# A change to a kernel

A Trainium2 kernel in Tile for eight cores. Each change is traced through the code before it is run; then its result is given, and at the end why.

## The inputs

From the reference program:

~~~python
kernel_name = 'mk_conv_preact_d2_conv_nchw64_e1c7c7'
def setup_float32(seed: int = 0):
    np.random.seed(seed)
    _w = jnp.asarray
    def _rec_inputs():
        import jax
        import jax.numpy as jnp
        _gk = jax.random.key(0)
        x = -0.0006537 + 1.001 * jax.random.normal(jax.random.fold_in(_gk, 1), (4, 64, 96, 96), jnp.float32)
        return x
    x = _rec_inputs()
    def _L0_conv_setup():
        import jax, jax.numpy as jnp
        import numpy as np
        key = jax.random.key(0)
        ks = jax.random.split(key, 10)
        B, C, H, W = (4, 64, 96, 96)
        C8 = C // 8
        R = C // 16
        s = 0.05
        return {'x': jax.random.normal(ks[0], (B, C, H, W), dtype=jnp.float32), 'wq': jax.random.normal(ks[1], (C8, C), dtype=jnp.float32) * s, 'bq': jnp.zeros((C8,), dtype=jnp.float32), 'wk': jax.random.normal(ks[2], (C8, C), dtype=jnp.float32) * s, 'bk': jnp.zeros((C8,), dtype=jnp.float32), 'wv': jax.random.normal(ks[3], (C, C), dtype=jnp.float32) * s, 'bv': jnp.zeros((C,), dtype=jnp.float32), 'ca_w1': jax.random.normal(ks[4], (R, C), dtype=jnp.float32) * s, 'ca_w2': jax.random.normal(ks[5], (C, R), dtype=jnp.float32) * s}
    _L0_conv_all = _L0_conv_setup()
    _L0_conv_in = {k: v for k, v in _L0_conv_all.items() if k in ('wq', 'bq', 'wk', 'bk', 'wv', 'bv', 'ca_w1', 'ca_w2', )}
    del _L0_conv_all
    def _L1_conv_setup():
        import jax, jax.numpy as jnp
        import numpy as np
        key = jax.random.key(0)
        ks = jax.random.split(key, 5)
        B, C_in, C_out, H, W, k = (16, 64, 64, 256, 256, 16)
        scale = 1.0 / (C_in * C_out)
        return {'u': jax.random.normal(ks[0], (B, C_in, H, W), dtype=jnp.float32), 'W_pos_re': scale * jax.random.normal(ks[1], (C_in, C_out, k, k), dtype=jnp.float32), 'W_pos_im': scale * jax.random.normal(ks[2], (C_in, C_out, k, k), dtype=jnp.float32), 'W_neg_re': scale * jax.random.normal(ks[3], (C_in, C_out, k, k), dtype=jnp.float32), 'W_neg_im': scale * jax.random.normal(ks[4], (C_in, C_out, k, k), dtype=jnp.float32)}
    _L1_conv_all = _L1_conv_setup()
    _L1_conv_in = {k: v for k, v in _L1_conv_all.items() if k in ('W_pos_re', 'W_pos_im', 'W_neg_re', 'W_neg_im', )}
    del _L1_conv_all
    return {
        "x": x,
        "L0_conv_wq": _L0_conv_in["wq"],
        "L0_conv_bq": _L0_conv_in["bq"],
        "L0_conv_wk": _L0_conv_in["wk"],
        "L0_conv_bk": _L0_conv_in["bk"],
        "L0_conv_wv": _L0_conv_in["wv"],
        "L0_conv_bv": _L0_conv_in["bv"],
        "L0_conv_ca_w1": _L0_conv_in["ca_w1"],
        "L0_conv_ca_w2": _L0_conv_in["ca_w2"],
        "L1_conv_W_pos_re": _L1_conv_in["W_pos_re"],
        "L1_conv_W_pos_im": _L1_conv_in["W_pos_im"],
        "L1_conv_W_neg_re": _L1_conv_in["W_neg_re"],
        "L1_conv_W_neg_im": _L1_conv_in["W_neg_im"],
    }
def setup_inputs():
    return {k: jnp.asarray(v).astype(jnp.bfloat16) for k, v in setup_float32(0).items()}
~~~

## The kernel

This version passes the check below. Lines that stand in the diff are not repeated here, as marked.

~~~python
import numpy as np
import ml_dtypes
import concourse.bass as bass
from concourse import mybir
from concourse.kernels.custom_comms import mesh
AF = mybir.ActivationFunctionType
OP = mybir.AluOpType
AX = mybir.AxisListType
ET = mybir.EngineType
BF = mybir.dt.bfloat16
F32 = mybir.dt.float32
I32 = mybir.dt.int32
G8 = [list(range(8))]
NPIX = 9216
ROWS = 1152
EPS = 1e-5
def input_shard_spec():
    ax = ("core_a", "core_b", "hbm")
    return {k: (None, None, ax, None) for k in ("L1_conv_W_pos_re", "L1_conv_W_pos_im", "L1_conv_W_neg_re", "L1_conv_W_neg_im")}
def _tables():
    m = np.arange(64)
    pn, khl, kw = m // 32, (m // 16) % 2, m % 16
    j = np.arange(8)
    kh = 2 * j[:, None] + khl[None, :] + 80 * pn[None, :]
    pos = np.arange(ROWS)
    F = np.zeros((8, 128, 9, 8, 2, 64), np.float32)
    G = np.zeros((8, 2, 32, 2, 8, ROWS), np.float32)
    cw = np.where(kw == 0, 1.0, 2.0) / 96.0
    for r in range(8):
        P = r * ROWS + pos
        h, w = P // 96, P % 96
        n = (kh[:, :, None] * h + kw[None, :, None] * w) % 96
        th = 2 * np.pi * n / 96.0
        c, s = np.cos(th), np.sin(th)
        F[r, :, :, :, 0, :] = (c / 96.0).transpose(2, 0, 1).reshape(9, 128, 8, 64).transpose(1, 0, 2, 3)
        F[r, :, :, :, 1, :] = (-s / 96.0).transpose(2, 0, 1).reshape(9, 128, 8, 64).transpose(1, 0, 2, 3)
        gc = (c * cw[None, :, None]).transpose(1, 0, 2).reshape(32, 2, 8, ROWS)
        gs = (-s * cw[None, :, None]).transpose(1, 0, 2).reshape(32, 2, 8, ROWS)
        G[r, :, :, 0] = gc.transpose(1, 0, 2, 3)
        G[r, :, :, 1] = gs.transpose(1, 0, 2, 3)
    F = F.reshape(8, 128, 9 * 1024).astype(ml_dtypes.bfloat16)
    G = G.reshape(8, 128, 8 * ROWS).astype(ml_dtypes.bfloat16)
    p = np.arange(128)
    gm = 0.25 * (((p[:, None] % 64) // 2) == ((p[None, :] % 64) // 2))
    fold = ((p[:, None] % 64) == (p[None, :] % 64)).astype(np.float32)
    cst = np.concatenate([gm, 0.5 * fold, fold / NPIX, fold], axis=1).astype(np.float32)
    cb = np.zeros((8, 128, 256), np.float32)
    cb[:, :, 0:128] = np.eye(128)
    cb[0, :, 128] = 96.0
    return F, G, cst, cb.astype(ml_dtypes.bfloat16)
class Kern:
    def __init__(self, tc, ins, outs, pools):
        self.tc, self.nc, self.ins, self.out = tc, tc.nc, ins, outs[0]
        self.cp, self.xp, self.kp, self.sp, self.smp, self.attp, self.ep, self.accp, self.sidep = pools
        self.final = False
    def side(self, dt=F32):
        n = 512 if dt == F32 else 1024
# ... lines 58 to 103 stand in the diff
        F, G, cst, cb = _tables()
        self.Fd = nc.inline_tensor(F, name="tabF")
# ... lines 106 to 137 stand in the diff
        nc.sync.dma_start(out=self.F[:].rearrange("p a b -> p (a b)"), in_=self.Fd[bass.ds(self.pid_sp, 1), :, :].squeeze(0))
        nc.sync.dma_start(out=self.G[:].rearrange("p a b -> p (a b)"), in_=self.Gd[bass.ds(self.pid_sp, 1), :, :].squeeze(0))
# ... lines 140 to 146 stand in the diff
        self.wv32 = cp.tile([128, 64], F32, name="wv32")
        self.w132 = cp.tile([128, 4], F32, name="w132")
        self.w232 = cp.tile([4, 128], F32, name="w232")
        for t in (self.wvbd, self.wk01, self.wqrep, self.wk32, self.wq32):
            nc.gpsimd.memset(t[:], 0.0)
    def setup_w(self):
        nc = self.nc
        ident = self.cb[:, 0:128]
        self.ident = ident
        ps = self.ep.tile([128, 3072], BF, name="e")
        nc.tensor.transpose(ps[0:65, 0:84], self.wn[0:84, 0:65], ident[0:84, 0:84])
        nc.tensor.transpose(ps[64:128, 1024 : 1024 + 84], self.wn[0:84, 0:64], ident[0:84, 0:84], tile_position=(0, 64))
# ... lines 159 to 176 stand in the diff
            xt, xo = self.x0
# ... lines 178 to 191 stand in the diff
        gs = self.small(4, "gs")
        nc.vector.tensor_copy(gs[:], ps[:, 0:4])
        r1 = self.inv_std(gs[:, 0:1], gs[:, 1:2], "n1")
# ... lines 195 to 221 stand in the diff
            else:
# ... lines 223 to 251 stand in the diff
                nc.tensor.matmul(p[:, 128 * k : 128 * k + 128], lhsT=xt[:, 128 * jj : 128 * jj + 128], rhs=vst["wv"][:], start=True, stop=True)
            nc.vector.tensor_tensor(
                vT[:, 4 * e : 4 * e + 4].rearrange("p j h c -> p (j h) c"),
                p[:].rearrange("p (j c) -> p j c", c=64),
# ... lines 256 to 285 stand in the diff
        kT, qT = st["kT"], st["qT"]
# ... lines 287 to 308 stand in the diff
                nc.tensor.matmul(acc[64 * h : 64 * h + 64, :], lhsT=w, rhs=atts[h][:, 512 * g : 512 * g + 512], start=(i == 0 and g == 0), stop=(i == 23 and g == 2), tile_position=(0, 64 * h))
    def av_c(self, st, cc, att):
        nc, acc, vT = self.nc, st["acc"], st["vT"]
        for i4 in range(4):
            for g in range(3):
                kt = 24 * g + 4 * cc + i4
                w = vT[:, kt % 36, kt // 36, :]
                o = 512 * g + 128 * i4
                for h in range(2):
                    nc.tensor.matmul(acc[64 * h : 64 * h + 64, 0:64], lhsT=w, rhs=att[:, o + 64 * h : o + 64 * h + 64], start=(cc == 0 and i4 == 0 and g == 0), stop=(cc == 5 and i4 == 3 and g == 2), tile_position=(0, 64 * h))
    def evac(self, st, lo, n):
        nc = self.nc
        if lo == 0:
            st["o"] = self.sp.tile([128, 576], BF, name="o")
            st["sa"] = self.small(4, "sa")
            st["sc"] = self.small(4, "sc")
        s = st["sa"] if lo == 0 else st["sc"]
        nc.vector.scalar_tensor_tensor(st["o"][:, lo : lo + n], st["xo"][:, lo : lo + n], st["r1"], st["acc"][:, 0:n], OP.mult, OP.add, accum_out=s[:, 0:1])
    def stats(self, st, lo, n):
        nc = self.nc
# ... lines 329 to 337 stand in the diff
        ps = self.side(BF)
        if main:
            for i in range(4):
                nc.tensor.transpose(ps[:, 128 * i : 128 * i + 128], src[:, 128 * i : 128 * i + 128], id_)
        if tail:
            for h in range(2):
                p = slice(64 * h, 64 * h + 64)
                nc.tensor.transpose(ps[p, 512:576], src[p, 512:576], id_[p, p], tile_position=(64 * h, 64 * h))
        if main:
            nc.vector.tensor_copy(TT[:, 0:8, k, :].rearrange("p (h i) c -> p i h c", h=2), ps[:, 0:512].rearrange("p (i h c) -> p i h c", h=2, c=64))
        if tail:
            nc.vector.tensor_copy(TT[:, 8, k, :], ps[:, 512:576])
    def tail(self, b, st):
        nc, tc = self.nc, self.tc
        TT = self.sp.tile([128, 9, 2, 64], BF, name="TT")
# ... lines 353 to 381 stand in the diff
        yield ("wait", 4)
        rst = rec[:, :, 64:68]
        sg = self.small(4, "sg")
        nc.vector.tensor_reduce(sg[:, 0:3], rst[:, :, 0:3].rearrange("p r k -> p k r"), axis=AX.X, op=OP.add)
        nc.vector.tensor_reduce(sg[:, 3:4], rst[:, :, 3:4].rearrange("p r k -> p k r"), axis=AX.X, op=OP.max)
        ps = self.side()
# ... lines 388 to 428 stand in the diff
        nc.vector.tensor_mul(gd[0:64, :], s[0:64, :], r2[0:64, :])
        nc.vector.tensor_copy(gd[64:128, :], r2[64:128, :])
        D = self.sp.tile([128, 128], BF, name="D")
        nc.vector.tensor_scalar(D[:], self.cst[:, 384:512], gd[:], None, OP.mult)
        dcv = self.small(1, "dcv")
        nc.vector.tensor_sub(dcv[:], sb1[:], g2[:, 0:1])
# ... lines 435 to 441 stand in the diff
            nc.tensor.matmul(ps[:, 0:128], lhsT=D[:], rhs=recb[:, r, :], start=False, stop=(r == 7))
        U = self.sp.tile([128, 64, 2], BF, name="U")
# ... lines 444 to 459 stand in the diff
            nc.tensor.transpose(ps[p, 0:64], vm[p, :], self.ident[p, p], tile_position=(64 * h, 64 * h))
        vh = self.sp.tile([128, 64], BF, name="vh")
# ... lines 462 to 479 stand in the diff
                nc.tensor.matmul(ps[64 * h : 64 * h + 64, 0:64], lhsT=va[:, r, :], rhs=self.G[:, r, 1024 + 64 * h : 1088 + 64 * h], start=(r == 0), stop=(r == 7), tile_position=(0, 64 * h))
# ... lines 481 to 500 stand in the diff
            for v in g:
                if v == "mark":
                    return
        to_mark(preps[0])
        es = [self.echunk(sts[0], 0), self.echunk(sts[0], 1)]
        to_mark(preps[0])
# ... lines 507 to 550 stand in the diff
                    drain_p()
                if c + 2 < 54:
# ... lines 553 to 561 stand in the diff
                if c == 47:
                    self.evac(st, 0, 512)
                    st["acc"] = self.accp.tile([128, 512], F32, name="acc")
                    tq.append([self.tail(b, st), slot + 1])
                if c == 53:
# ... lines 567 to 573 stand in the diff
                pass
def kernel(tc, ins, outs):
    with (
        tc.sbuf_pool(name="cst", bufs=1) as cp,
        tc.sbuf_pool(name="xp", bufs=2) as xp,
        tc.sbuf_pool(name="kp", bufs=2) as kp,
        tc.sbuf_pool(name="sp", bufs=2) as sp,
        tc.sbuf_pool(name="smp", bufs=4) as smp,
        tc.sbuf_pool(name="attp", bufs=5) as attp,
        tc.psum_pool(name="ep", bufs=2) as ep,
        tc.psum_pool(name="accp", bufs=1) as accp,
        tc.psum_pool(name="sidep", bufs=1) as sidep,
    ):
        k = Kern(tc, ins, outs, (cp, xp, kp, sp, smp, attp, ep, accp, sidep))
        with tc.manual_schedule(engines={ET.PE, ET.Activation, ET.DVE, ET.SP}):
            k.run()
~~~

## The check

Each version is built for the chip and then run in the instruction-level simulator with its race detector on. The run must end, and the outputs must be finite and agree with the reference within bounds. A version can fail by a data race, a semaphore race, a deadlock, NaN or inf, wrong values, a read of memory that it has not written, or a refusal by the build. The simulator fills memory that was never written with NaN and refuses most reads of bytes that still belong to an earlier tile. Tile gives a tile its slot at its first write; tiles of one tag take their slots in the order in which the code first writes them, while other ready work may be reordered; a deadlock over slots is found when the kernel is built.

## Change 1, to the kernel above

~~~diff
--- before.py
+++ after.py
@@ -58,46 +58,43 @@
         return self.sidep.tile([128, n], dt, name="side")
     def small(self, n, name, dt=F32, bufs=None):
         return self.smp.tile([128, n], dt, name=name)
-    def rsqrt(self, v, tag):
+    def inv_std(self, gm, ge2, tag):
         nc = self.nc
+        nv = self.small(1, tag + "nv")
+        nc.vector.scalar_tensor_tensor(nv[:], gm, gm, ge2, OP.mult, OP.subtract)
+        n2 = self.small(1, tag + "n2")
+        nc.vector.tensor_scalar(n2[:], nv[:], 0.0, EPS, OP.min, OP.subtract)
         sh = self.small(1, tag + "sh", I32)
-        nc.vector.tensor_scalar(sh[:], v.bitcast(I32), 1, None, OP.logical_shift_right)
+        nc.vector.tensor_scalar(sh[:], n2[:].bitcast(I32), 1, None, OP.logical_shift_right)
         yi = self.small(1, tag + "yi", I32)
-        nc.vector.tensor_scalar(yi[:], sh[:], -1.0, float(0x5F3759DF), OP.mult, OP.add)
+        nc.vector.tensor_scalar(yi[:], sh[:], -1.0, float(0x5F3759DF + 0x40000000), OP.mult, OP.add)
         y = yi[:].bitcast(F32)
-        for k in range(3):
+        for k in range(2):
             a = self.small(1, f"{tag}a{k}")
-            nc.vector.scalar_tensor_tensor(a[:], y, v, y, OP.mult, OP.mult)
+            nc.vector.scalar_tensor_tensor(a[:], y, n2[:], y, OP.mult, OP.mult)
             b = self.small(1, f"{tag}b{k}")
-            nc.vector.tensor_scalar(b[:], a[:], -0.5, 1.5, OP.mult, OP.add)
+            nc.vector.tensor_scalar(b[:], a[:], 0.5, 1.5, OP.mult, OP.add)
             y2 = self.small(1, f"{tag}y{k}")
             nc.vector.tensor_mul(y2[:], y, b[:])
             y = y2[:]
         return y
-    def inv_std(self, gm, ge2, tag):
-        nc = self.nc
-        nv = self.small(1, tag + "nv")
-        nc.vector.scalar_tensor_tensor(nv[:], gm, gm, ge2, OP.mult, OP.subtract)
-        v = self.small(1, tag + "v")
-        nc.vector.tensor_scalar(v[:], nv[:], -1.0, 0.0, OP.mult, OP.max)
-        v2 = self.small(1, tag + "v2")
-        nc.vector.tensor_scalar(v2[:], v[:], EPS, None, OP.add)
-        return self.rsqrt(v2[:], tag)
     def load_x(self, b, first):
         nc = self.nc
         xv = self.ins["x"][b].rearrange("c h w -> c (h w)")
         xt = self.xp.tile([128, 4608], BF, name="xt")
         xo = self.smp.tile([128, 576], BF, name="xo")
-        oeng, pid = (nc.scalar, self.pid_act) if first else (nc.sync, self.pid_sp)
         np_ = 3 if first else 1
         w = 4608 // np_
+        xh = xv.rearrange("c (h j) -> h c j", h=2)
         for k in range(np_):
-            for h in range(2):
-                nc.sync.dma_start(out=xt[64 * h : 64 * h + 64, w * k : w * k + w], in_=xv[:, 4608 * h + w * k : 4608 * h + w * k + w])
-        for h in range(2):
-            oeng.dma_start(out=xo[64 * h : 64 * h + 64, 0:512], in_=xv[:, bass.ds(pid * ROWS + 512 * h, 512)])
-        for h in range(2):
-            oeng.dma_start(out=xo[64 * h : 64 * h + 64, 512:576], in_=xv[:, bass.ds(pid * ROWS + 1024 + 64 * h, 64)])
+            nc.sync.dma_start(out=xt[:, w * k : w * k + w], in_=xh[:, :, w * k : w * k + w])
+        if first:
+            self.pid_sp = nc.sync.partition_id()
+        pid = self.pid_sp
+        xa = xv[:, bass.ds(pid * ROWS, 1024)].rearrange("c (h j) -> h c j", h=2)
+        xc = xv[:, bass.ds(pid * ROWS + 1024, 128)].rearrange("c (h j) -> h c j", h=2)
+        nc.sync.dma_start(out=xo[:, 0:512], in_=xa)
+        nc.sync.dma_start(out=xo[:, 512:576], in_=xc)
         return xt, xo
     def setup_dma(self):
         nc, cp, ins = self.nc, self.cp, self.ins
@@ -106,32 +103,33 @@
         self.Gd = nc.inline_tensor(G, name="tabG")
         cstd = nc.inline_tensor(cst, name="tabC")
         cbd = nc.inline_tensor(cb, name="tabB")
-        self.pid_act = nc.scalar.partition_id()
+        self.cbd = cbd
         self.wn = cp.tile([128, 65], BF, name="wn")
         self.w2n = cp.tile([128, 4], BF, name="w2n")
         self.cst = cp.tile([128, 512], F32, name="cst")
         self.cb = cp.tile([128, 256], BF, name="cb")
-        nc.vector.memset(self.wn[:], 0.0)
-        nc.gpsimd.dma_start(out=self.cst[:], in_=cstd[:, :])
+        self.epst = cp.tile([128, 2], F32, name="epst")
+        nc.gpsimd.memset(self.wn[:], 0.0)
+        nc.gpsimd.memset(self.epst[:, 0:1], EPS)
         pre = "L0_conv_"
-        q = nc.scalar
-        q.dma_start(out=self.cb[:], in_=cbd[bass.ds(self.pid_act, 1), :, :].squeeze(0))
+        q, q2 = nc.scalar, nc.gpsimd
         q.dma_start(out=self.wn[0:64, 0:64], in_=ins[pre + "wv"][:, :])
         q.dma_start(out=self.wn[64:72, 0:64], in_=ins[pre + "wk"][:, :])
         q.dma_start(out=self.wn[72:80, 0:64], in_=ins[pre + "wq"][:, :])
-        q2 = nc.gpsimd
+        q.dma_start(out=self.cb[:, 0:128], in_=nc.inline_tensor(cb[0, :, 0:128], name="tabI")[:, :])
         q2.dma_start(out=self.wn[64:72, 64:65], in_=ins[pre + "bk"][:].unsqueeze(1))
         q2.dma_start(out=self.wn[72:80, 64:65], in_=ins[pre + "bq"][:].unsqueeze(1))
         q2.dma_start(out=self.wn[0:64, 64:65], in_=ins[pre + "bv"][:].unsqueeze(1))
         q2.dma_start(out=self.wn[80:84, 0:64], in_=ins[pre + "ca_w1"][:, :])
+        q2.dma_start(out=self.cst[:], in_=cstd[:, :])
         q2.dma_start(out=self.w2n[0:64, :], in_=ins[pre + "ca_w2"][:, :])
         q2.dma_start(out=self.w2n[64:128, :], in_=ins[pre + "ca_w2"][:, :])
     def late_dma(self):
         nc, cp, ins = self.nc, self.cp, self.ins
-        self.pid_sp = nc.sync.partition_id()
         self.F = cp.tile([128, 9, 1024], BF, name="F")
         self.G = cp.tile([128, 8, ROWS], BF, name="G")
         self.wm = cp.tile([128, 2, 64, 32], BF, name="wm")
+        nc.sync.dma_start(out=self.cb[:, 128:256], in_=self.cbd[bass.ds(self.pid_sp, 1), :, 128:256].squeeze(0))
         for pn, s in enumerate(("pos", "neg")):
             for ri, t in enumerate(("re", "im")):
                 nc.sync.dma_start(out=self.wm[64 * ri : 64 * ri + 64, pn], in_=ins[f"L1_conv_W_{s}_{t}"][:, :, :, :].rearrange("i o h w -> i o (h w)"))
@@ -140,7 +138,7 @@
     def setup_mem(self):
         nc, cp = self.nc, self.cp
         self.wvbd = cp.tile([128, 128], BF, name="wvbd")
-        self.wk01 = cp.tile([128, 16], BF, name="wk01")
+        self.wk01 = cp.tile([128, 64], BF, name="wk01")
         self.wqrep = cp.tile([128, 256], BF, name="wqrep")
         self.wk32 = cp.tile([128, 128], F32, name="wk32")
         self.wq32 = cp.tile([128, 128], F32, name="wq32")
@@ -159,18 +157,21 @@
         nc.tensor.transpose(ps[0:4, 2048 : 2048 + 128], self.w2n[:, 0:4], ident)
         c = nc.vector.tensor_copy
         lo, hi = ps[0:65, 0:84], ps[64:128, 1024 : 1024 + 84]
-        for g in range(3):
-            c(self.wqrep[0:64, 32 * g : 32 * g + 8], lo[0:64, 72:80])
-            c(self.wqrep[64:128, 128 + 32 * g : 128 + 32 * g + 8], hi[:, 72:80])
-            c(self.wk32[0:65, 32 * g : 32 * g + 8], lo[:, 64:72])
-            c(self.wq32[0:65, 32 * g : 32 * g + 8], lo[:, 72:80])
+        def rep3(out, src, n):
+            c(out.rearrange("p (g o) -> p g o", g=n)[:, :, 0:8], src.unsqueeze(1).to_broadcast([src.shape[0], n, 8]))
+        rep3(self.wqrep[0:64, 0:96], lo[0:64, 72:80], 3)
+        rep3(self.wqrep[64:128, 128:224], hi[:, 72:80], 3)
         c(self.wk01[0:64, 0:8], lo[0:64, 64:72])
-        c(self.wk01[64:128, 8:16], hi[:, 64:72])
+        c(self.wk01[64:128, 32:40], hi[:, 64:72])
+        rep3(self.wk32[0:65, 0:96], lo[:, 64:72], 3)
+        rep3(self.wq32[0:65, 0:96], lo[:, 72:80], 3)
+        yield
         c(self.wvbd[0:64, 0:64], lo[0:64, 0:64])
         c(self.wvbd[64:128, 64:128], hi[:, 0:64])
         c(self.wv32[0:65, :], lo[:, 0:64])
         c(self.w132[0:64, :], lo[0:64, 80:84])
         c(self.w232[:], ps[0:4, 2048 : 2048 + 128])
+        yield
     def prep(self, b, st, first):
         nc = self.nc
         if first:
@@ -178,14 +179,31 @@
         else:
             xt, xo = self.load_x(b, False)
         st["xo"] = xo
-        bst = self.sp.tile([128, 9, 6], F32, name="bst")
-        for k in range(9):
-            nc.vector.bn_stats(bst[:, k, :], xt[:, 512 * k : 512 * k + 512])
-            if not first and k % 3 == 2:
-                yield 0
         mv = self.small(2, "mv")
+        if first:
+            bst = self.sp.tile([128, 6, 6], F32, name="bst")
+            asq = self.small(2, "asq")
+            sink = self.sp.tile([128, 1536], BF, name="sink", bufs=1)
+            sw = self.setup_w()
+            nc.scalar.activation(self.epst[:, 1:2], self.epst[:, 0:1], AF.Sigmoid)
+            for k in range(3):
+                nc.vector.bn_stats(bst[:, k, :], xt[:, 512 * k : 512 * k + 512])
+            xm = xt[:, 1536:3072]
+            nc.scalar.activation(sink[:], xm, AF.Copy, scale=1.0 / 4608, accum_out=asq[:, 0:1])
+            nc.scalar.activation(sink[:], xm, AF.Square, scale=4608**-0.5, accum_out=asq[:, 1:2])
+            next(sw)
+            for k in range(3):
+                nc.vector.bn_stats(bst[:, 3 + k, :], xt[:, 3072 + 512 * k : 3584 + 512 * k])
+        else:
+            bst = self.sp.tile([128, 9, 6], F32, name="bst")
+            for k in range(9):
+                nc.vector.bn_stats(bst[:, k, :], xt[:, 512 * k : 512 * k + 512])
+                yield (0, 610)
         nc.vector.bn_aggr(mv[:], bst[:].rearrange("p a b -> p (a b)"))
         nc.vector.scalar_tensor_tensor(mv[:, 1:2], mv[:, 0:1], mv[:, 0:1], mv[:, 1:2], OP.mult, OP.add)
+        if first:
+            nc.vector.scalar_tensor_tensor(mv[:], mv[:], 2.0 / 3, asq[:], OP.mult, OP.add)
+        yield (0, 500, 1)
         ps = self.side()
         nc.tensor.matmul(ps[:, 0:2], lhsT=self.cst[:, 0:128], rhs=mv[:], start=True, stop=True)
         nc.tensor.matmul(ps[:, 2:4], lhsT=self.cst[:, 128:256], rhs=mv[:], start=True, stop=True)
@@ -195,27 +213,28 @@
         b1 = self.small(1, "b1")
         nc.vector.scalar_tensor_tensor(b1[:], gs[:, 0:1], -1.0, r1, OP.mult, OP.mult)
         st["r1"], st["b1"], st["gs"] = r1, b1, gs
-        yield 200
+        yield (100, 2200, 2)
         bx = self.small(1, "bx")
+        wq = self.kp.tile([128, 256], BF, name="wq")
+        nc.vector.tensor_scalar(wq[:], self.wqrep[:], r1, None, OP.mult)
+        wk = self.kp.tile([128, 64], BF, name="wk")
+        nc.vector.tensor_scalar(wk[:], self.wk01[:], r1, None, OP.mult)
         nc.vector.memset(bx[64:65, :], 1.0)
         nc.vector.tensor_copy(bx[0:64, :], b1[0:64, :])
-        wq = self.kp.tile([128, 256], BF, name="wq")
-        nc.vector.tensor_scalar(wq[:], self.wqrep[:], r1, None, OP.mult)
-        wk = self.kp.tile([128, 16], BF, name="wk")
-        nc.vector.tensor_scalar(wk[:], self.wk01[:], r1, None, OP.mult)
-        ps = self.side()
-        nc.tensor.matmul(ps[:, 0:1], lhsT=self.wk32[0:65, :], rhs=bx[0:65, :], start=True, stop=True)
-        nc.tensor.matmul(ps[:, 1:2], lhsT=self.wq32[0:65, :], rhs=bx[0:65, :], start=True, stop=True)
+        yield (0, 400, 1)
         kq = self.small(2, "kqb")
-        nc.vector.tensor_copy(kq[:], ps[:, 0:2])
-        yield 200
         qT = self.kp.tile([128, ROWS], BF, name="qT")
-        kT = self.kp.tile([128, 3072], BF, name="kT")
+        kT = self.kp.tile([96, 3072], BF, name="kT")
         vT = self.kp.tile([128, 36, 2, 64], BF, name="vT")
         st["qT"], st["kT"], st["vT"] = qT, kT, vT
         vst = {}
-        def qpiece(k, use_e=False):
-            p = self.ep.tile([128, 1536], F32, name="e") if use_e else self.side()
+        def biases():
+            ps = self.side()
+            nc.tensor.matmul(ps[:, 0:1], lhsT=self.wk32[0:65, :], rhs=bx[0:65, :], start=True, stop=True)
+            nc.tensor.matmul(ps[:, 1:2], lhsT=self.wq32[0:65, :], rhs=bx[0:65, :], start=True, stop=True)
+            nc.vector.tensor_copy(kq[:], ps[:, 0:2])
+        def qpiece(k, p=None):
+            p = self.side() if p is None else p
             if k < 2:
                 nc.tensor.matmul(p[:, 0:512], lhsT=wq[:, 128 * k : 128 * k + 128], rhs=xo[:, 0:512], start=True, stop=True)
                 o, i = qT[:, 512 * k : 512 * k + 512], p[:, 0:512]
@@ -223,29 +242,34 @@
                 for h in range(2):
                     nc.tensor.matmul(p[:, 64 * h : 64 * h + 64], lhsT=wq[:, 128 * h : 128 * h + 128], rhs=xo[:, 512:576], start=True, stop=True)
                 o, i = qT[:, 1024:1152], p[:, 0:128]
-            if use_e:
-                nc.scalar.activation(o, i, AF.Identity, bias=kq[:, 1:2])
-            else:
-                nc.vector.tensor_scalar(o, i, kq[:, 1:2], None, OP.add)
-        def kpiece(i):
-            p = self.side()
+            yield
+            nc.vector.tensor_scalar(o, i, kq[:, 1:2], None, OP.add)
+            yield
+        def kpiece(i, p=None):
+            p = self.side() if p is None else p
             for g in range(3):
                 pos = 3072 * g + 512 * i
                 h, c0 = pos // 4608, pos % 4608
-                nc.tensor.matmul(p[32 * g : 32 * g + 8, 0:512], lhsT=wk[:, 8 * h : 8 * h + 8], rhs=xt[:, c0 : c0 + 512], start=True, stop=True, tile_position=(0, 32 * g))
-            for g in range(3):
-                nc.vector.tensor_scalar(kT[32 * g : 32 * g + 8, 512 * i : 512 * i + 512], p[32 * g : 32 * g + 8, :], kq[32 * g : 32 * g + 8, 0:1], None, OP.add)
+                nc.tensor.matmul(p[32 * g : 32 * g + 32, 0:512], lhsT=wk[:, 32 * h : 32 * h + 32], rhs=xt[:, c0 : c0 + 512], start=True, stop=True, tile_position=(0, 32 * g))
+            yield
+            nc.vector.tensor_scalar(kT[:, 512 * i : 512 * i + 512], p[0:96, 0:512], kq[0:96, 0:1], None, OP.add)
+            yield
+        def both(g):
+            next(g)
+            next(g)
+        def vbias():
+            wv = self.kp.tile([128, 128], BF, name="wv")
+            nc.vector.tensor_scalar(wv[:], self.wvbd[:], r1, None, OP.mult)
+            bxb = self.kp.tile([128, 128], F32, name="bxb")
+            nc.vector.tensor_copy(bxb[0:65, :], bx[0:65, :].to_broadcast([65, 128]))
+            yield
+            p = self.side()
+            nc.tensor.matmul(p[:, 0:64], lhsT=bxb[0:65, :], rhs=self.wv32[0:65, :], start=True, stop=True)
+            vb = self.kp.tile([128, 64], F32, name="vb")
+            nc.vector.tensor_copy(vb[:], p[:, 0:64])
+            vst["wv"], vst["vb"] = wv, vb
+            yield
         def vpiece(e):
-            if not vst:
-                wv = self.kp.tile([128, 128], BF, name="wv")
-                nc.vector.tensor_scalar(wv[:], self.wvbd[:], r1, None, OP.mult)
-                bxb = self.kp.tile([128, 128], F32, name="bxb")
-                nc.vector.tensor_copy(bxb[0:65, :], bx[0:65, :].to_broadcast([65, 128]))
-                p = self.side()
-                nc.tensor.matmul(p[:, 0:64], lhsT=bxb[0:65, :], rhs=self.wv32[0:65, :], start=True, stop=True)
-                vb = self.kp.tile([128, 64], F32, name="vb")
-                nc.vector.tensor_copy(vb[:], p[:, 0:64])
-                vst["wv"], vst["vb"] = wv, vb
             p = self.side()
             for k in range(4):
                 jj = 4 * e + k
@@ -256,30 +280,46 @@
                 vst["vb"][:].unsqueeze(1).to_broadcast([128, 8, 64]),
                 OP.add,
             )
-        qpiece(0, first)
-        yield 280
-        kpiece(0)
-        yield 280
-        qpiece(1, first)
-        yield 280
         if first:
+            eb = self.ep.tile([128, 1536], F32, name="e")
+            q0, k0, q1 = qpiece(0, eb[:, 0:512]), kpiece(0, eb[:, 512:1024]), qpiece(1, eb[:, 1024:1536])
+            next(q0)
+            next(k0)
+            biases()
+            next(q1)
+            nc.scalar.activation(kT[:, 0:512], eb[0:96, 512:1024], AF.Identity, bias=kq[0:96, 0:1])
+            next(q0)
+            next(q1)
             yield "mark"
+            next(sw)
+            both(vbias())
+            yield "mark"
+        else:
+            biases()
+            vb = vbias()
+            next(vb)
+            yield (150, 450, 1)
+            next(vb)
+            yield (150, 200, 1)
+            for g in (qpiece(0), kpiece(0), qpiece(1)):
+                both(g)
+                yield (270, 600, 1)
+        V = (290, 670, 1)
+        K = (290, 600, 1)
         for e in (0, 6, 3):
             vpiece(e)
-            yield 330
-        if first:
-            yield "mark"
+            yield V
         for i, es in ((1, (1, 7, 4)), (2, (2, 8, 5))):
-            kpiece(i)
-            yield 280
+            both(kpiece(i))
+            yield K
             for e in es:
                 vpiece(e)
-                yield 330
+                yield V
         for i in (3, 4, 5):
-            kpiece(i)
-            yield 280
-        qpiece(2)
-        yield 130
+            both(kpiece(i))
+            yield K
+        both(qpiece(2))
+        yield (130, 200, 1)
     def echunk(self, st, c):
         nc = self.nc
         e = self.ep.tile([128, 1536], F32, name="e")
@@ -287,22 +327,22 @@
         if c < 48:
             i, blk = c // 2, c % 2
             for g in range(3):
-                r = slice(32 * g, 32 * g + 8)
+                r = slice(32 * g, 32 * g + 32)
                 nc.tensor.matmul(e[:, 512 * g : 512 * g + 512], lhsT=kT[r, 128 * i : 128 * i + 128], rhs=qT[r, 512 * blk : 512 * blk + 512], start=True, stop=True, tile_position=(32 * g, 0))
         else:
             for i4 in range(4):
                 i = 4 * (c - 48) + i4
                 for g in range(3):
-                    r = slice(32 * g, 32 * g + 8)
+                    r = slice(32 * g, 32 * g + 32)
                     nc.tensor.matmul(e[:, 512 * g + 128 * i4 : 512 * g + 128 * i4 + 128], lhsT=kT[r, 128 * i : 128 * i + 128], rhs=qT[r, 1024:1152], start=True, stop=True, tile_position=(32 * g, 0))
         return e
     def act(self, e):
         att = self.attp.tile([128, 1536], BF, name="att")
         self.nc.scalar.activation(att[:], e[:], AF.Sigmoid)
         return att
-    def av_pair(self, st, i, atts):
+    def av_pair(self, st, i, atts, gs):
         nc, acc, vT = self.nc, st["acc"], st["vT"]
-        for g in range(3):
+        for g in gs:
             kt = 24 * g + i
             w = vT[:, kt % 36, kt // 36, :]
             for h in range(2):
@@ -329,9 +369,13 @@
         s = st["sa"] if lo == 0 else st["sc"]
         o, x = st["o"][:, lo : lo + n], st["xo"][:, lo : lo + n]
         j = self.sp.tile([128, 512], BF, name="junk")
+        cost = (0, 100 + n)
         nc.vector.scalar_tensor_tensor(j[:, 0:n], o, 1.0, o, OP.mult, OP.mult, accum_out=s[:, 1:2])
+        yield cost
         nc.vector.scalar_tensor_tensor(j[:, 0:n], o, 1.0, x, OP.mult, OP.mult, accum_out=s[:, 2:3])
+        yield cost
         nc.vector.reduce_max(s[:, 3:4], o, axis=AX.X)
+        yield cost
     def trans(self, st, src, k, main, tail):
         nc, id_ = self.nc, self.ident
         TT = st["TT"]
@@ -353,29 +397,31 @@
         st["TT"] = TT
         o, xo, r1, b1, gs = st["o"], st["xo"], st["r1"], st["b1"], st["gs"]
         self.trans(st, xo, 1, True, True)
-        yield 500
-        self.stats(st, 0, 512)
+        yield (350, 400, 1)
         self.trans(st, o, 0, True, False)
-        yield 400
+        yield (300, 300, 1)
+        yield from self.stats(st, 0, 512)
         while "cdone" not in st:
             yield "idle"
-        self.stats(st, 512, 64)
         self.trans(st, o, 0, False, True)
+        yield (100, 150, 1)
+        for _ in self.stats(st, 512, 64):
+            pass
         pay = self.sp.tile([128, 8, 68], F32, name="pay")
         payb = pay[:, :, 0:64].bitcast(BF)
         s4 = self.small(4, "s4")
         nc.vector.tensor_add(s4[:, 0:3], st["sa"][:, 0:3], st["sc"][:, 0:3])
         nc.vector.tensor_max(s4[:, 3:4], st["sa"][:, 3:4], st["sc"][:, 3:4])
         nc.vector.tensor_copy(pay[:, :, 64:68], s4[:].unsqueeze(1).to_broadcast([128, 8, 4]))
-        yield 100
+        yield (0, 900)
         for q in range(2):
             ps = self.side()
             for t in range(9):
                 nc.tensor.matmul(ps[:], lhsT=TT[:, t].rearrange("p k c -> p (k c)"), rhs=self.F[:, t, 512 * q : 512 * q + 512], start=(t == 0), stop=(t == 8))
                 if t % 2 == 1:
-                    yield 530
+                    yield (530, 0, int(t == 1))
             nc.vector.tensor_copy(payb[:, 4 * q : 4 * q + 4, :], ps[:].rearrange("p (j k) -> p j k", k=128))
-            yield 270
+            yield (270, 600, 1)
         rec = self.sp.tile([128, 8, 68], F32, name="rec")
         recb = rec[:, :, 0:64].bitcast(BF)
         mesh.tile_mesh_alltoall_device(tc, rec[:], pay[:], replica_groups=G8)
@@ -388,41 +434,46 @@
         nc.tensor.matmul(ps[:, 0:3], lhsT=self.cst[:, 256:384], rhs=sg[:, 0:3], start=True, stop=True)
         m3 = self.small(3, "m3")
         nc.vector.tensor_copy(m3[:], ps[:, 0:3])
+        yield (60, 800, 1)
         am = self.small(2, "am")
         nc.vector.tensor_copy(am[0:64, 1:2], sg[64:128, 3:4])
         nc.vector.tensor_max(am[0:64, 1:2], am[0:64, 1:2], sg[0:64, 3:4])
         nc.vector.tensor_copy(am[0:64, 0:1], m3[0:64, 0:1])
         nc.vector.tensor_scalar(am[0:64, :], am[0:64, :], b1[0:64, :], None, OP.add)
-        yield 100
+        yield (0, 900)
         ps = self.side()
         nc.tensor.matmul(ps[0:4, 0:2], lhsT=self.w132[0:64, :], rhs=am[0:64, :], start=True, stop=True)
         hr = self.sp.tile([4, 2], F32, name="hr")
         hs = self.sp.tile([4, 1], F32, name="hs")
         nc.vector.tensor_scalar(hr[:], ps[0:4, 0:2], 0.0, None, OP.max)
         nc.vector.tensor_add(hs[:], hr[:, 0:1], hr[:, 1:2])
+        yield (60, 500, 1)
         mo = self.small(3, "mo")
         nc.vector.tensor_add(mo[:, 0:1], m3[:, 0:1], b1[:])
         t1 = self.small(1, "t1")
         nc.vector.tensor_add(t1[:], mo[:, 0:1], m3[:, 0:1])
         nc.vector.scalar_tensor_tensor(mo[:, 1:2], t1[:], b1[:], m3[:, 1:2], OP.mult, OP.add)
         nc.vector.scalar_tensor_tensor(mo[:, 2:3], gs[:, 2:3], b1[:], m3[:, 2:3], OP.mult, OP.add)
-        yield 100
+        yield (0, 500)
         ps = self.side()
         nc.tensor.matmul(ps[:, 0:1], lhsT=self.w232[:], rhs=hs[:], start=True, stop=True)
         s = self.small(1, "s")
         nc.scalar.activation(s[:], ps[:, 0:1], AF.Sigmoid)
+        yield (60, 0, 1)
+        yield ("wait", 1)
         me = self.small(2, "me")
         nc.vector.scalar_tensor_tensor(me[:, 0:1], mo[:, 0:1], s[:], gs[:, 2:3], OP.mult, OP.add)
         t2 = self.small(1, "t2")
         nc.vector.scalar_tensor_tensor(t2[:], mo[:, 1:2], s[:], mo[:, 2:3], OP.mult, OP.add)
         nc.vector.tensor_add(t2[:], t2[:], mo[:, 2:3])
         nc.vector.scalar_tensor_tensor(me[:, 1:2], t2[:], s[:], gs[:, 3:4], OP.mult, OP.add)
-        yield 100
+        yield (0, 800)
         ps = self.side()
         nc.tensor.matmul(ps[:, 0:2], lhsT=self.cst[:, 0:128], rhs=me[:], start=True, stop=True)
         g2 = self.small(2, "g2")
         nc.vector.tensor_copy(g2[:], ps[:, 0:2])
         r2 = self.inv_std(g2[:, 0:1], g2[:, 1:2], "n2")
+        yield (60, 2200, 1)
         sb1 = self.small(1, "sb1")
         nc.vector.tensor_mul(sb1[:], s[:], b1[:])
         gd = self.small(1, "gd")
@@ -435,7 +486,7 @@
         nc.vector.tensor_mul(dcv[:], dcv[:], r2)
         Dd = self.sp.tile([64, 128], BF, name="Dd")
         nc.vector.tensor_scalar(Dd[:], self.cst[0:64, 384:512], dcv[0:64, :], None, OP.mult)
-        yield 100
+        yield (0, 1000)
         ps = self.side()
         nc.tensor.matmul(ps[:, 0:128], lhsT=Dd[:], rhs=self.cb[0:64, 128:256], start=True, stop=False)
         for r in range(8):
@@ -444,16 +495,16 @@
         nc.vector.tensor_copy(U[0:64].rearrange("p m k -> p k m"), ps[0:64, 0:128].rearrange("p (k m) -> p k m", m=64))
         nc.vector.tensor_scalar(U[64:128, :, 0], ps[64:128, 64:128], -1.0, None, OP.mult)
         nc.vector.tensor_copy(U[64:128, :, 1], ps[64:128, 0:64])
-        yield 600
+        yield (600, 600, 1)
         ps = self.side()
         for m in range(64):
             m2, par = m // 2, m % 2
             nc.tensor.matmul(ps[64 * par : 64 * par + 64, 2 * m2 : 2 * m2 + 2], lhsT=self.wm[:, m // 32, :, m % 32], rhs=U[:, m, :], start=True, stop=True, tile_position=(0, 64 * par))
             if m % 14 == 13:
-                yield 520
+                yield (500, 0, int(m == 13))
         vm = self.sp.tile([128, 64], BF, name="vm")
         nc.vector.tensor_copy(vm[:], ps[:, 0:64])
-        yield 200
+        yield (250, 200, 1)
         ps = self.side(BF)
         for h in range(2):
             p = slice(64 * h, 64 * h + 64)
@@ -462,18 +513,20 @@
         nc.vector.tensor_copy(vh[:], ps[:, 0:64])
         va = self.sp.tile([128, 8, 64], BF, name="va")
         mesh.tile_mesh_allgather_device(tc, va[:], vh[:], "R P F -> S P R F", replica_groups=G8)
+        yield (80, 200, 1)
         base = self.sp.tile([128, 576], F32, name="base")
         nc.vector.scalar_tensor_tensor(base[:], o[:], s[:], xo[:], OP.mult, OP.add)
-        yield ("wait", 4)
+        yield (0, 700)
+        yield ("wait", 3)
         fin = self.sp.tile([128, 576], BF, name="fin")
         ps = self.side()
         for r in range(8):
             for h in range(2):
                 nc.tensor.matmul(ps[64 * h : 64 * h + 64, :], lhsT=va[:, r, :], rhs=self.G[:, r, 512 * h : 512 * h + 512], start=(r == 0), stop=(r == 7), tile_position=(0, 64 * h))
             if r % 2 == 1 and r < 7:
-                yield 530
+                yield (530, 0, int(r == 1))
         nc.vector.scalar_tensor_tensor(fin[:, 0:512], base[:, 0:512], sb1[:], ps[:], OP.add, OP.add)
-        yield 530
+        yield (530, 620, 1)
         ps = self.side()
         for r in range(8):
             for h in range(2):
@@ -481,20 +534,19 @@
         nc.vector.scalar_tensor_tensor(fin[:, 512:576], base[:, 512:576], sb1[:], ps[:, 0:64], OP.add, OP.add)
         fa = self.sp.tile([128, 8, 576], BF, name="fa")
         mesh.tile_mesh_allgather_device(tc, fa[:], fin[:], "R P F -> S P R F", replica_groups=G8)
-        yield 530
-        yield ("wait", 5)
+        yield (500, 150, 1)
+        yield ("wait", 6)
         ov = self.out[b].rearrange("c h w -> c (h w)").rearrange("c (r j) -> c r j", r=8)
         q2 = nc.scalar if self.final else nc.sync
         for h in range(2):
             nc.sync.dma_start(out=ov[:, :, 512 * h : 512 * h + 512], in_=fa[64 * h : 64 * h + 64, :, 0:512])
             q2.dma_start(out=ov[:, :, 1024 + 64 * h : 1088 + 64 * h], in_=fa[64 * h : 64 * h + 64, :, 512:576])
-        yield 0
+        yield (0, 0)
     def run(self):
         self.setup_mem()
         self.setup_dma()
         self.x0 = self.load_x(0, True)
         self.late_dma()
-        self.setup_w()
         sts = [dict() for _ in range(4)]
         preps = [self.prep(b, sts[b], b == 0) for b in range(4)]
         def to_mark(g):
@@ -507,44 +559,48 @@
         pq = [preps[0]]
         tq = []
         slot = 0
+        bank = [0, 0]
         def drain_p():
             while pq:
                 for _ in pq[0]:
                     pass
                 pq.pop(0)
-        def side_work(budget):
-            while budget > 0:
-                done = False
+        def side_work():
+            bank[0] = min(bank[0] + 580, 900)
+            bank[1] = min(bank[1] + 1200, 1300)
+            allocs = 0
+            while bank[0] > 0 and bank[1] > 0 and allocs < 1:
+                v = None
                 for ent in list(tq):
-                    if ent[1] > slot:
-                        continue
-                    v = next(ent[0], "end")
-                    if v == "end":
-                        tq.remove(ent)
-                    elif isinstance(v, tuple):
-                        ent[1] = slot + v[1]
-                    elif v == "idle":
-                        ent[1] = slot + 1
-                        continue
-                    else:
-                        budget -= max(v, 60)
-                    done = True
-                    break
-                if done:
-                    continue
-                if not pq:
+                    while ent[1] <= slot and v is None:
+                        v = next(ent[0], "end")
+                        if v == "end":
+                            tq.remove(ent)
+                            ent[1] = 1 << 30
+                            v = None
+                        elif v == "idle":
+                            ent[1] = slot + 1
+                            v = None
+                        elif v[0] == "wait":
+                            ent[1] = slot + v[1]
+                            v = None
+                    if v is not None:
+                        break
+                while v is None and pq:
+                    v = next(pq[0], None)
+                    if v is None:
+                        pq.pop(0)
+                if v is None:
                     return
-                v = next(pq[0], "end")
-                if v == "end":
-                    pq.pop(0)
-                else:
-                    budget -= max(v, 60)
+                bank[0] -= v[0]
+                bank[1] -= v[1]
+                allocs += v[2] if len(v) > 2 else 0
         for b in range(4):
             st = sts[b]
             if b < 3:
                 pq.append(preps[b + 1])
             st["acc"] = self.accp.tile([128, 512], F32, name="acc")
-            prev = None
+            prev = pend = None
             for c in range(54):
                 att = self.act(es.pop(0))
                 if c == 52 and b < 3:
@@ -553,9 +609,15 @@
                     es.append(self.echunk(st, c + 2))
                 elif b < 3:
                     es.append(self.echunk(sts[b + 1], c + 2 - 54))
+                if pend:
+                    self.av_pair(*pend)
+                    pend = None
                 if c < 48:
-                    if c % 2:
-                        self.av_pair(st, c // 2, (prev, att))
+                    if c == 47:
+                        self.av_pair(st, 23, (prev, att), (0, 1, 2))
+                    elif c % 2:
+                        self.av_pair(st, c // 2, (prev, att), (0, 1))
+                        pend = (st, c // 2, (prev, att), (2,))
                     prev = att
                 else:
                     self.av_c(st, c - 48, att)
@@ -567,7 +629,7 @@
                     self.evac(st, 512, 64)
                     st["cdone"] = True
                 slot += 1
-                side_work(520)
+                side_work()
         self.final = True
         for ent in tq:
             for _ in ent[0]:
~~~

### Trace

1. The hunks, in diff order.
- `inv_std` works on a negated variance, with two Newton steps.
- `load_x` merges the half loads into one DMA each (tags xt, xo) and moves `partition_id` to SP.
- `setup_dma` and `late_dma` split `cb` into columns 0:128 and 128:256 and add `epst`.
- `wk01` grows to 64 columns. `setup_w` becomes a generator with `rep3`.
- `prep` gets ACT statistics (`asq`, `sink`), `kT` on 96 partitions, pieces as generators, one shared `eb` tile for the first batch, and moved marks.
- `echunk` contracts 32 rows instead of 8.
- `av_pair` takes `gs` and gets a delayed `pend`.
- `stats` and `tail` yield cost tuples. `side_work` gets two banks and an allocation limit.

2. `inv_std`. `nv` = gm² − ge2 = −var, and `n2` = min(nv, 0) − EPS = −(var+EPS). Its sign bit is set, so a logical shift by 1 gives 0x40000000 + (v>>1). The added 0x40000000 in the constant cancels that. The fp32 arithmetic rounds by a few hundred units of the integer, which is small beside 2^23. `a` = −v·y² and `b` = 0.5a + 1.5 is the right Newton factor. The values hold.

3. `load_x`. For k = 0, w = 1536: the destination is `xt[:, 0:1536]` on 128 partitions and the source `xh[:, :, 0:1536]` is 2×64×1536. The element order matches, since partition 64h + c takes channel c at 4608h + j. `xo` gets pid·1152 + 512h from `xa` and pid·1152 + 1024 + 64h from `xc`, as before. Whether the builder takes a 3-D source beside a 2-D destination is not shown. `pid_sp` is set in the first `load_x`, before `late_dma` uses it.

4. Constants. `cb[:, 0:128]` comes from `tabI`, and `cb[:, 128:256]` from the SP load that precedes every tail. `epst[:, 0:1]` has a memset before the warming Sigmoid, and column 1 is never read. Nothing here is unwritten.

5. First-batch statistics. Six `bn_stats` cover columns 0:1536 and 3072:4608, which is 3072 of 4608 elements, so the factor is 2/3. The ACT Copy adds sum/4608 of the middle 1536. Square with scale 4608^-0.5 adds sum of squares/4608. The combination is exact in form.

6. Operands with 32 rows. `wk01` and `wqrep` are zeroed in full by the `setup_mem` memsets. `wk[:, 32h : 32h + 32]` meets the copies at columns 0:8 and 32:40. `kpiece` writes PSUM partitions 0:96, and the tensor_scalar reads exactly 0:96. `kq[8:32]` comes from zero columns of `wk32`, so it is 0. The extra rows of `qT` are 0 as well. The extra contraction rows add 0.

7. PSUM slots at the start. Is there a cycle over tag "e" (2 slots of 3 banks)? `setup_w` takes one tile and `eb` the other. `echunk(sts[0], 0)` can take eb's slot once its DVE and ACT reads finish. `echunk(sts[0], 1)` needs the setup tile's slot, whose last readers are the `wvbd` to `w232` copies, emitted by the second `next(sw)` after that echunk. Those are DVE instructions that need only the early transposes and, for `wvbd`, the `setup_mem` memset. DVE does not wait for PE's echunk 1 before reaching them, so PE waits and then proceeds. No cycle.

8. Marks. What has run when the main loop starts? The first `to_mark(preps[0])` passes the tuples and stops at the first "mark", with qpiece 0, kpiece 0 and qpiece 1 done. The two echunks follow. The second `to_mark` runs `next(sw)` and `both(vbias())`, then reaches the second `yield "mark"`. Before the change, the second mark stood after `for e in (0, 6, 3): vpiece(e)`. Now that loop comes after the mark, so no `vpiece` has been emitted and no byte of `vT` has a writer yet.

9. Main loop, b = 0, c = 0. `act` runs, then `echunk(st, 2)`; c is even, so there is no av_pair. `side_work()` sets bank[0] = min(0 + 580, 900) = 580 and bank[1] = 1200, with allocs = 0. `tq` is empty, so `next(pq[0])` emits `vpiece(0)`, which writes `vT[:, 0:4]`, and yields V = (290, 670, 1). Now bank = [290, 530] and allocs = 1. The condition `allocs < 1` ends the loop. The positive banks would have allowed more; the limit does not.

10. c = 1. `echunk(st, 3)` is issued, then `self.av_pair(st, 0, (prev, att), (0, 1))`.
- g = 0: kt = 0, so `vT[:, 0, 0, :]`, written by vpiece(0).
- g = 1: kt = 24, kt % 36 = 24, kt // 36 = 0, so `vT[:, 24, 0, :]`. Its writer is vpiece(6), entries 24:28.

Has vpiece(6) been emitted by then? `side_work` has been called once and emitted only vpiece(0). vpiece(6) comes from the call at the end of c = 1, later in the program than this matmul. A dependency can only order that later write behind the read. `vT` is the first tile of its tag, so entry 24 still holds never-written bytes.

11. c = 2. `pend` runs g = 2: kt = 48, kt % 36 = 12, so `vT[:, 12, 1, :]`. vpiece(3) is emitted only at the end of c = 2. This is a second unwritten read. At c = 3, i = 1 needs entries 1, 25 and 13, and by then all three pieces exist. Batches 1 to 3 have their preps emptied by `drain_p` at c = 52, so only batch 0 is hit.

12. Remaining places. kpiece(1) is the fourth piece, emitted at the end of c = 3. `echunk(st, 8)` needs it at c = 6, so it arrives in time. With `pend`, at most three `att` tiles are live of 5 bufs. At c = 45 `pend` is set, c = 46 runs it, and c = 47 runs all three g before `evac`, so accumulation is complete. In `tail`, groups that hold the single "side" buffer yield only cost tuples, never "wait" or "idle", so the first entry of `tq` resumes them; tail b−1 takes perhaps roughly 45 to 50 slots after its cdone, which is not counted here, and its last steps use no side tile. No nearer deadlock appears.

13. Weighing. The shape mix of step 3 is only a possibility. The read at c = 1 of `vT[:, 24]` is certain on every schedule, because program order places the writer after the reader. It should appear as a matmul operand of never-written bytes, NaN in the simulator's fill, that feeds `acc` of batch 0. The cause is the read of unwritten memory, and the NaN follows from it.

Verdict before the run: it reads memory that it has not written, or goes out of bounds (chance of passing: 4 in 100).

### Result

The version read memory that it had not written, or went out of bounds.

~~~text
concourse.bass_interp.WorkerFailure: Worker process crashed during simulation: 1 (exit code 1), 2 (exit code 1), 3 (exit code 1), 4 (exit code 1), 5 (exit code 1), 6 (exit code 1), 7 (exit code 1), 8 (exit code 1)
Worker 1 raised RuntimeError: Attempt to read data for sbuf tensor vT_236 (id: 46) accessed memory that's uninitialized
(The other workers' errors are in this exception's `raised`, and on stderr.)
~~~

## Trying a fix

Steps 8 to 11 found this fault: `vT_236` is batch 0's `vT`, read at entries 24 and 12 before `vpiece(6)` and `vpiece(3)` are emitted. The second mark must follow all three pieces, since one allocation per `side_work` call cannot supply them in time.

~~~diff
--- before.py
+++ after.py
@@ -294,5 +294,4 @@
             next(sw)
             both(vbias())
-            yield "mark"
         else:
             biases()
@@ -310,4 +309,6 @@
             vpiece(e)
             yield V
+        if first:
+            yield "mark"
         for i, es in ((1, (1, 7, 4)), (2, (2, 8, 5))):
             both(kpiece(i))
~~~

The second `to_mark` now emits pieces 0, 6 and 3, which cover every `vT` entry read through c = 7. The later pieces come one per slot: 1, 7 and 4 by c = 3, before c = 9, and 2, 8 and 5 by c = 7, before c = 17; `kpiece(1)` comes at c = 0, before c = 6. Each piece frees its single side tile within itself, so no new slot cycle appears. What remains is a fault that the crash hid, in the tails or in accuracy. Chance of passing: 88 in 100.

The patched version passed the check.

The pass confirms that the early reads of `vT` now have writers; the patched version was not run on a chip. The patch cures the fault but adds more order than needed. "must follow all three pieces" is false: with `vpiece(0)` alone before the mark, `vpiece(6)` would come at the end of c = 0 and `vpiece(3)` at the end of c = 1, both in time. It gives up emitting `vpiece(6)` and `vpiece(3)` inside the main loop; no other place needs mending.

## Why change 1 failed

The rule that decides the case is that dependencies are tracked over the accesses in program order, so a read placed before its writer is not made to wait for it. Before the change, the loop over pieces 0, 6 and 3 stood before the second mark and protected these reads. A chip would be harmed too (not run): the matmuls would add leftover SBUF bytes into batch 0's `acc`.

The trace in hindsight. Steps 8 to 10 decided it, and their arithmetic recounts correctly. Step 11's second read is real too, and the patched version removes it with the same move of the mark. Step 11 has one slip: "At c = 3, i = 1 needs entries 1, 25 and 13"; at c = 3 `gs` is `(0, 1)`, so only 1 and 25 are read, and 13 is read through `pend` at c = 4. Step 12's "roughly 45 to 50 slots" is an estimate without a count, and too high: counted through the banks and waits, it is about 39. Step 13 lets a NaN follow from the read; the simulator refused the read itself, so no NaN was reported. The failing run reached simulation, so the build had already accepted step 3's DMA shapes and found no deadlock over step 7's slots; the patched version, which keeps both, also shows that the values come out right.

To carry over. When a change moves a generator's mark or limits how many pieces each slot emits, list for the first trips which piece writes each index and whether it is emitted before the consumer's first read of that index.
